# A change to a kernel

A Trainium2 kernel in raw Bass. Each change is traced through the code before it is run; then its result is given, and at the end why.

## The inputs

The reference program's inputs, by name, type and shape:

~~~text
x: float32 [128, 64, 128]
ctx_1024: float32 [128, 64, 128]
mask_1x1xSxS2_ik0: int32 [1, 1, 64, 64]
L0_attn_Wq: float32 [128, 128]
L0_attn_Wk: float32 [128, 128]
L0_attn_Wv: float32 [128, 128]
L0_attn_Wo: float32 [128, 128]
L0_xattn_Wq: float32 [128, 128]
L0_xattn_bq: float32 [128]
L0_xattn_Wk: float32 [128, 128]
L0_xattn_bk: float32 [128]
L0_xattn_Wv: float32 [128, 128]
L0_xattn_bv: float32 [128]
L0_xattn_Wo: float32 [128, 128]
L0_xattn_bo: float32 [128]
L0_ffn_gate_W: float32 [8, 128]
L0_ffn_gate_b: float32 [8]
L0_ffn_wi_W: float32 [512, 128]
L0_ffn_wi_b: float32 [512]
L0_ffn_wo_W: float32 [128, 512]
L0_ffn_wo_b: float32 [128]
L0_ffn_lora_A: float32 [8, 4, 128]
L0_ffn_lora_B: float32 [8, 512, 4]
L1_attn_Wq: float32 [128, 128]
L1_attn_bq: float32 [128]
L1_attn_Wk: float32 [128, 32]
L1_attn_bk: float32 [32]
L1_attn_Wv: float32 [128, 32]
L1_attn_bv: float32 [32]
L1_attn_Wc: float32 [32, 64]
L1_attn_We: float32 [64, 32]
L1_attn_Wo: float32 [128, 128]
L1_attn_bo: float32 [128]
L1_attn_gamma: float32 [128]
L1_attn_beta: float32 [128]
L1_xattn_Wq: float32 [128, 128]
L1_xattn_Wkv: float32 [256, 128]
L1_xattn_Wout: float32 [128, 128]
L1_xattn_lna_g: float32 [128]
L1_xattn_lna_b: float32 [128]
L1_xattn_lnb_g: float32 [8]
L1_xattn_lnb_b: float32 [8]
L1_xattn_Wqh: float32 [8, 8]
L1_xattn_bqh: float32 [8]
L1_xattn_Wkh: float32 [8, 8]
L1_xattn_bkh: float32 [8]
L1_xattn_Wvh: float32 [8, 8]
L1_xattn_bvh: float32 [8]
L1_xattn_theta: float32 []
L1_xattn_threshold: float32 []
L1_xattn_factor: float32 []
L1_xattn_temp: float32 []
L1_ffn_cn_w1: float32 [128, 128]
L1_ffn_cn_b1: float32 [128]
L1_ffn_cn_w2: float32 [128, 64]
L1_ffn_cn_b2: float32 [64]
L1_ffn_cn_w3: float32 [64, 32]
L1_ffn_cn_b3: float32 [32]
L1_ffn_cn_w4: float32 [32, 1]
L1_ffn_cn_b4: float32 [1]
L1_ffn_gc_w1: float32 [128, 64]
L1_ffn_gc_b1: float32 [64]
L1_ffn_gc_w2: float32 [64, 32]
L1_ffn_gc_b2: float32 [32]
L1_ffn_gc_w3: float32 [32, 1]
L1_ffn_gc_b3: float32 [1]
L1_ffn_adaptive_range: float32 [1]
L2_attn_m1_in_w: float32 [512, 128]
L2_attn_m1_conv_w: float32 [256, 4]
L2_attn_m1_conv_b: float32 [256]
L2_attn_m1_xproj_w: float32 [40, 256]
L2_attn_m1_dt_w: float32 [256, 8]
L2_attn_m1_dt_b: float32 [256]
L2_attn_m1_Alog: float32 [256, 16]
L2_attn_m1_D: float32 [256]
L2_attn_m1_out_w: float32 [128, 256]
L2_attn_m2_in_w: float32 [512, 128]
L2_attn_m2_conv_w: float32 [256, 4]
L2_attn_m2_conv_b: float32 [256]
L2_attn_m2_xproj_w: float32 [40, 256]
L2_attn_m2_dt_w: float32 [256, 8]
L2_attn_m2_dt_b: float32 [256]
L2_attn_m2_Alog: float32 [256, 16]
L2_attn_m2_D: float32 [256]
L2_attn_m2_out_w: float32 [128, 256]
L2_attn_norm_g: float32 [128]
L2_attn_norm_b: float32 [128]
L2_attn_ffn_g: float32 [128]
L2_attn_ffn_b: float32 [128]
L2_attn_ff1_w: float32 [512, 128]
L2_attn_ff1_b: float32 [512]
L2_attn_ff2_w: float32 [128, 512]
L2_attn_ff2_b: float32 [128]
L2_xattn_Wq: float32 [128, 512]
L2_xattn_Wk: float32 [128, 512]
L2_xattn_Wv: float32 [128, 512]
L2_xattn_Wo: float32 [512, 128]
L2_xattn_bo: float32 [128]
L2_ffn_w_router: float32 [128]
L2_ffn_W_qkv: float32 [384, 128]
L2_ffn_W_out: float32 [128, 128]
L2_ffn_g1: float32 [128]
L2_ffn_g2: float32 [128]
L2_ffn_W1: float32 [341, 128]
L2_ffn_W2: float32 [341, 128]
L2_ffn_W3: float32 [128, 341]
L3_attn_W_qkv: float32 [128, 4096]
L3_attn_W_out: float32 [2048, 128]
L3_xattn_wq_w: float32 [128, 128]
L3_xattn_wq_b: float32 [128]
L3_xattn_wk_w: float32 [128, 128]
L3_xattn_wk_b: float32 [128]
L3_xattn_wv_w: float32 [128, 128]
L3_xattn_wv_b: float32 [128]
L3_xattn_out_w: float32 [128, 128]
L3_xattn_out_b: float32 [128]
L3_ffn_router_w: float32 [128, 8]
L3_ffn_w1: float32 [8, 128, 256]
L3_ffn_w2: float32 [8, 256, 128]
~~~

## The kernel

This version passes the check below. Parts that the changes do not touch are left out, as marked.

~~~python
import math
from contextlib import ExitStack
import numpy as np
import concourse.bass as bass
from concourse import mybir
from concourse.alu_op_type import AluOpType as ALU
F32 = mybir.dt.float32
BF16 = mybir.dt.bfloat16
I32 = mybir.dt.int32
ACT = mybir.ActivationFunctionType
AX = mybir.AxisListType.X
P = 128
D = 128
S = 64
TPG = 4
# ... lines 16 to 18 left out
class Core:
    def __init__(self, nc, ctx, groups):
        def sb(name, shape, dt=F32):
            return ctx.enter_context(nc.sbuf_tensor(name, shape, dt))
        self.nc, self.NG, self.NT = nc, groups, groups * TPG
        pad = self.NT + 2 * TPG
        self.X = sb("X", [P, pad, D])
        self.Y = sb("Y", [P, pad, D])
        self.MV = sb("MV", [P, pad, 2])
        self.RS = sb("RS", [P, pad])
        self.NM = sb("NM", [P, pad])
# ... lines 30 to 32 left out
        self.ident = sb("ident", [P, P])
        self.ones = sb("ones", [P, P])
class Scope:
    def __init__(self, nc, ctx, name):
        self.nc, self.ctx, self.name = nc, ctx, name
# ... lines 38 to 42 left out
    def sb(self, name, shape, dt=F32):
        return self.ctx.enter_context(self.nc.sbuf_tensor(f"{self.name}_{name}", shape, dt))
    def ps(self, name, shape):
        return self.ctx.enter_context(self.nc.psum_tensor(f"{self.name}_{name}", shape, F32))
    def sem(self, name):
        self.sems.append(self.nc.alloc_semaphore(name=f"{self.name}_{name}"))
        return self.sems[-1]
def bc(ap, shape):
    return ap.to_broadcast(shape)
# ... lines 52 to 54 left out
        sc = Scope(nc, ctx, "load")
        steps = C.NT // ROW_TILES
        loaded, zeroed = sc.sem("loaded"), sc.sem("zeroed")
        x_loaded = [sc.sem(f"x_loaded{n}") for n in range(steps)]
        st = sc.sb("st", [P, ROW_TILES, 6])
        mv = sc.sb("mv", [P, ROW_TILES, 2])
        block = ctx.enter_context(nc.Block())
        @block.sync
        def _(sp):
            for n in range(steps):
                tiles = slice(n * ROW_TILES, (n + 1) * ROW_TILES)
                sp.dma_start(C.X[:, tiles, :], x.rearrange("(n p) d -> p n d", p=P)[:, tiles, :]).then_inc(x_loaded[n], 16)
            sp.dma_start(C.ident[:], constants["ident"]).then_inc(loaded, 16)
        @block.gpsimd
        def _(pool):
            nc.gpsimd.memset(C.Y[:], 0.0).then_inc(zeroed, 1)
            nc.gpsimd.memset(C.ones[:], 1.0).then_inc(zeroed, 1)
            nc.gpsimd.memset(C.X[:, C.NT:, :], 0.0).then_inc(zeroed, 1)
            nc.gpsimd.memset(C.MV[:, C.NT:, :], 0.0).then_inc(zeroed, 1)
        @block.vector
        def _(dve):
            for n in range(steps):
                dve.wait_ge(x_loaded[n], 16)
                row_stats(nc, dve, C, C.X, st, mv, n, ROW_TILES)
                dve.drain()
            dve.wait_ge(loaded, 16)
ROW_TILES = 16
# ... lines 82 to 90 left out
    def __init__(self, C, sc, eps, second=None):
        self.C, self.eps, self.second = C, eps, second
        self.shifted, self.rooted = sc.sem("shifted_var"), sc.sem("rooted_var")
    def dve(self, dve):
        C, nc = self.C, self.C.nc
# ... lines 96 to 114 left out
    def act(self, act):
        for n in range(1 if self.second is None else 2):
            act.wait_ge(self.shifted, n + 1)
            self.C.nc.scalar.activation(self.C.tmp[:], self.C.tmp[:], ACT.Sqrt).then_inc(self.rooted, 1)
class InnerScales:
    def __init__(self, C, sc, eps, mean_square):
        self.C, self.eps, self.mean_square = C, eps, mean_square
        self.shifted, self.rooted = sc.sem("shifted_var"), sc.sem("rooted_var")
    def dve(self, dve):
        C, nc = self.C, self.C.nc
# ... lines 125 to 139 left out
    def act(self, act):
        act.wait_ge(self.shifted, 1)
        self.C.nc.scalar.activation(self.C.tmp[:], self.C.tmp[:], ACT.Sqrt).then_inc(self.rooted, 1)
NH, HD = 16, 8
NB = NH // 2
RG, HR = 4, 4
UT = 2
UPG = TPG // UT
VW = HD + 1
def attn16(C, name, mode, W, kT_dram=None):
    nc = C.nc
    cross, linear, rank = mode in ("ctx", "mask"), mode == "linear", mode == "rank"
    to_y = linear or rank
    with ExitStack() as ctx:
        sc = Scope(nc, ctx, name)
        sb, ps, sem = sc.sb, sc.ps, sc.sem
        wq, wo = sb("wq", [P, D]), sb("wo", [P, D])
        bq, bv = sb("bq", [P, 1]), sb("bv", [P, 1])
        bo = sb("bo", [1, D])
        hmask = sb("hmask", [P, HR])
        bkm = sb("bkm", [P, HR])
        if linear:
            wk, wv = sb("wk", [P, 32]), sb("wv", [P, 32])
            wc, we = sb("wc", [32, S]), sb("we", [S, D])
            bk32, bv32 = sb("bk32", [32, 1]), sb("bv32", [32, 1])
            k32, c64 = sb("k32", [32, 2, GT]), sb("c64", [S, 2, GT])
        else:
            wk, wv = sb("wk", [P, D]), sb("wv", [P, D])
            bk = sb("bk", [P, 1])
# ... lines 169 to 180 left out
            tril = sb("tril", [P, S])
# ... lines 182 to 186 left out
        xn, xnT = sb("xn", [P, TPG, D]), sb("xnT", [P, GT])
# ... lines 188 to 191 left out
        vbd = sb("vbd", [P, SPG, NB, 2, VW])
        s1 = sb("s1", [P, UPG, UT, NH, S])
        mx = sb("mx", [P, UT, NH])
        pT = sb("pT", [P, 2, 4, P])
        rden = sb("rden", [P, UT, NH])
        on, oT = sb("on", [P, UT, D]), sb("oT", [P, UT, P])
        st, mv = sb("st", [P, UT, 6]), sb("mv", [P, TPG, 2])
        ps_s = ps("ps_s", [P, RG, UT * HR * S])
        ps_t = ps("ps_t", [P, 2, 4 * P])
        ps_j = ps("ps_j", [P, GT])
        ps_o = ps("ps_o", [P, 512])
        o_acc = ps_o[:, 0:UT * NH * VW].rearrange("p (t h e) -> p t h e", t=UT, e=VW)
        j_tr = ps_j[:, 0:UT * P].rearrange("p (t q) -> p t q", t=UT)
        j_out = ps_j[:, UT * P:2 * UT * P].rearrange("p (t q) -> p t q", t=UT)
        loaded, prepared = sem("loaded"), sem("prepared")
        kv_loaded = sem("kv_loaded")
        xn_ready, xT_done, xT_ready = sem("xn_ready"), sem("xT_done"), sem("xT_ready")
        q_done, q_ready = sem("q_done"), sem("q_ready")
        k_done, k_ready, v_done, v_ready = sem("k_done"), sem("k_ready"), sem("v_done"), sem("v_ready")
# ... lines 211 to 213 left out
        scores_done, scores_read = sem("scores_done"), sem("scores_read")
        shifted, probs = sem("shifted"), sem("probs")
        pT_done, pT_ready = sem("pT_done"), sem("pT_ready")
        pv_done, on_ready = sem("pv_done"), sem("on_ready")
        oT_done, oT_ready = sem("oT_done"), sem("oT_ready")
        out_done, out_read = sem("out_done"), sem("out_read")
        scales = NormScales(C, sc, 1e-5, 1e-6 if rank else None)
        block = ctx.enter_context(nc.Block())
        loads = [(wq, W["wq"]), (wo, W["wo"]), (wk, W["wk"]), (wv, W["wv"]), (hmask, W["hmask"])]
# ... lines 223 to 240 left out
        n_loaded = 16 * len(loads)
# ... lines 242 to 295 left out
            def turn_output(w):
                pe.wait_ge(on_ready, w + 1)
                for t in range(UT):
                    last = nc.tensor.transpose(j_tr[:, t, :], on[:, t, :], C.ident[:])
                last.then_inc(oT_done, 1)
            def project_output(w):
                pe.wait_ge(oT_ready, w + 1)
                for t in range(UT):
                    last = nc.tensor.matmul(j_out[:, t, :], oT[:, t, :], wo[:], start=True, stop="bo" not in W)
                    if "bo" in W:
                        last = nc.tensor.matmul(j_out[:, t, :], C.ones[0:1, :], bo[0:1, :], start=False, stop=True)
                last.then_inc(out_done, 1)
# ... lines 308 to 395 left out
            def output_copy(w):
                act.wait_ge(oT_done, w + 1)
                if cross:
                    last = nc.scalar.activation(oT[:], j_tr, ACT.Identity, bias=bv[:, 0:1])
                else:
                    last = nc.scalar.activation(oT[:], j_tr, ACT.Copy)
                last.then_inc(oT_ready, 1)
# ... lines 403 to 652 left out
def attn16_table(C, name, mode, W, kT_dram=None):
    nc = C.nc
    rope, mask = mode == "rope", mode == "mask"
    cross = not rope
    UC = UT * P
    USEQ = UT * 2
    last_unit = C.NG * UPG - 1
    with ExitStack() as ctx:
        sc = Scope(nc, ctx, name)
        sb, ps, sem = sc.sb, sc.ps, sc.sem
        wq, wo, wk, wv = (sb(n, [P, D]) for n in ("wq", "wo", "wk", "wv"))
        bq, bk, bv = (sb(n, [P, 1]) for n in ("bq", "bk", "bv"))
        bo = sb("bo", [1, D])
        hmask, table, rep = sb("hmask", [P, HR]), sb("table", [P, NH, S]), sb("rep", [P, P])
# ... lines 667 to 672 left out
        xn, xnT = sb("xn", [P, UT, D]), sb("xnT", [P, 2, UC])
# ... lines 674 to 676 left out
        vbd = sb("vbd", [P, 2, USEQ, NB, 2, VW])
        s1, mx = sb("s1", [P, 2, RG, UT * HR, S]), sb("mx", [P, RG, UT * HR])
        pT = sb("pT", [P, 2 * UT, 4, P])
        rden, on, oT = sb("rden", [P, UT, NH]), sb("on", [P, UT, D]), sb("oT", [P, UT, P])
        st, mv = sb("st", [P, UT, 6]), sb("mv", [P, TPG, 2])
        ps_s, ps_t = ps("ps_s", [P, RG, UT * HR * S]), ps("ps_t", [P, 2, 4 * P])
        ps_a, ps_b = ps("ps_a", [P, 512]), ps("ps_b", [P, 512])
        o_acc = ps_a[:, 0:UT * NH * VW].rearrange("p (t h e) -> p t h e", t=UT, e=VW)
        tiles = lambda a: a.rearrange("p (t q) -> p t q", q=P)
        t_out, t_in, t_on = ps_t[:, 0, 0:UC], ps_t[:, 1, 0:UC], ps_t[:, 1, UC:2 * UC]
        seqs = lambda a: a.rearrange("p (s k) -> p s k", k=S)
        loaded, prepared = sem("loaded"), sem("prepared")
        kv_loaded = [sem("kv_loaded0"), sem("kv_loaded1")]
        xn_ready, xT_done, xT_ready = sem("xn_ready"), sem("xT_done"), sem("xT_ready")
        k_done, k_read, q_done, q_read = sem("k_done"), sem("k_read"), sem("q_done"), sem("q_read")
        kf_ready, kbd_ready, q_ready = sem("kf_ready"), sem("kbd_ready"), q_read if cross else sem("q_ready")
        v_done, vbd_ready = sem("v_done"), sem("vbd_ready")
        scores_done, shifted, exped = sem("scores_done"), sem("shifted"), sem("exped")
        pT_done, pT_ready = sem("pT_done"), sem("pT_ready")
        pv_done, on_ready, oT_done, oT_ready = sem("pv_done"), sem("on_ready"), sem("oT_done"), sem("oT_ready")
        out_done, out_read, begun = sem("out_done"), sem("out_read"), sem("begun")
        scales = NormScales(C, sc, 1e-5)
        block = ctx.enter_context(nc.Block())
        loads = [(wq, W["wq"]), (wo, W["wo"]), (wk, W["wk"]), (wv, W["wv"]), (hmask, W["hmask"]), (table, W["table"])]
# ... lines 701 to 706 left out
        n_loaded = 16 * len(loads)
        n_prepared = 2
# ... lines 709 to 725 left out
        def _(pe):
            pe.wait_ge(loaded, n_loaded)
            pe.wait_ge(prepared, n_prepared)
            def turn_rows(w):
                pe.wait_ge(xn_ready, w + 1)
                for t in range(UT):
                    last = nc.tensor.transpose(t_in[:, t * P:(t + 1) * P], xn[:, t, :], C.ident[:])
                last.then_inc(xT_done, 1)
# ... lines 734 to 749 left out
            def values(w, par):
                pe.wait_ge(k_read, w + 1)
                for s in range(USEQ):
                    for b in range(2):
                        last = nc.tensor.matmul(ps_b[S * b:S * b + S, s * D:(s + 1) * D], kvb[:, par, s * S:(s + 1) * S], wv[:],
                                                start=True, stop=True)
                last.then_inc(v_done, 1)
            def scores(w, par):
# ... lines 758 to 779 left out
            def weigh_values(w, par):
# ... lines 781 to 792 left out
            def turn_output(w):
                pe.wait_ge(on_ready, w + 1)
                for t in range(UT):
                    last = nc.tensor.transpose(t_on[:, t * P:(t + 1) * P], on[:, t, :], C.ident[:])
                last.then_inc(oT_done, 1)
            def project_output(w):
# ... lines 799 to 805 left out
            def slot(w, i, u, weigh=True, project=True):
# ... lines 807 to 860 left out
        def _(act):
# ... lines 862 to 864 left out
            def normalise_rows(w):
                for t in range(UT):
                    n = w * UT + t
                    last = nc.scalar.activation(xn[:, t, :], C.X[:, bass.ds(n, 1), :].rearrange("p a d -> p (a d)"), ACT.Identity,
                                                scale=C.RS[:, bass.ds(n, 1)], bias=C.NM[:, bass.ds(n, 1)])
                last.then_inc(xn_ready, 1)
            def rows_copy(w, par):
                act.wait_ge(xT_done, w + 1)
                nc.scalar.activation(xnT[:, par, :], t_in, ACT.Copy).then_inc(xT_ready, 1)
# ... lines 874 to 890 left out
            def output_copy(w):
                act.wait_ge(oT_done, w + 1)
                if cross:
                    last = nc.scalar.activation(oT[:], tiles(t_on), ACT.Identity, bias=bv[:, 0:1])
                else:
                    last = nc.scalar.activation(oT[:], tiles(t_on), ACT.Copy)
                last.then_inc(oT_ready, 1)
# ... lines 898 to 901 left out
            def slot(w, u, weigh=True):
# ... lines 903 to 937 left out
        def _(pool):
# ... lines 939 to 943 left out
            def rotated(w, par):
                pool.wait_ge(k_read, w + 1)
                pool.sem_inc(begun, 1)
                pool.wait_ge(kbd_ready, w)
                pool.sem_inc(begun, 1)
                nc.gpsimd.tensor_tensor(kf[:], part_k[:, 0, :], part_k[:, 1, :], ALU.add).then_inc(kf_ready, 1)
                pool.wait_ge(q_read, w + 1)
                pool.sem_inc(begun, 1)
                nc.gpsimd.tensor_tensor(qT[:, par, :], part_q[:, 0, :], part_q[:, 1, :], ALU.add).then_inc(q_ready, 1)
            if rope:
                pool.wait_ge(k_read, 1)
                pool.sem_inc(begun, 1)
                nc.gpsimd.tensor_tensor(kf[:], part_k[:, 0, :], part_k[:, 1, :], ALU.add).then_inc(kf_ready, 1)
                pool.wait_ge(q_read, 1)
                pool.sem_inc(begun, 1)
# ... lines 959 to 966 left out
        def _(dve):
            tt, ts = nc.vector.tensor_tensor, nc.vector.tensor_scalar
            scales.dve(dve)
            dve.wait_ge(loaded, n_loaded)
# ... lines 971 to 990 left out
            nc.vector.memset(st[:], 0.0).then_inc(prepared, 1)
            dve.drain()
            def shift(w, par):
                dve.wait_ge(scores_done, w + 1)
# ... lines 995 to 997 left out
                tt(s1[:, par, :, :, :], heads, bc(mx[:].unsqueeze(3), [P, RG, UT * HR, S]), ALU.subtract).then_inc(shifted, 1)
            def normalise(w):
                dve.wait_ge(pv_done, w + 1)
                nc.vector.reciprocal(rden[:], o_acc[:, :, :, HD])
                dve.drain()
                tt(on[:].rearrange("p t (h e) -> p t h e", e=HD), o_acc[:, :, :, 0:HD],
                   bc(rden[:].unsqueeze(3), [P, UT, NH, HD]), ALU.mult).then_inc(on_ready, 1)
            def diagonal_values(w, par):
                dve.wait_ge(v_done, w + 1)
                for e in range(2):
                    r = slice(S * e, S * e + S)
                    last = nc.vector.tensor_copy(vbd[r, par, :, :, e, 0:HD],
                                                 ps_b[r, :].rearrange("p (s n e d) -> p s n e d", s=USEQ, n=NB, e=2)[:, :, :, e, :])
                last.then_inc(vbd_ready, 1)
            def residual(w, i, u):
                dve.wait_ge(out_done, w + 1)
                rows_ = C.X[:, bass.ds(w * UT, UT), :]
                tt(rows_, tiles(t_out), rows_, ALU.add).then_inc(out_read, 1)
# ... lines 1016 to 1032 left out
            def take_queries(w, par, first=False):
# ... lines 1034 to 1040 left out
                else:
                    ts(qT[:, par, :], ps_a[:, 0:UC], bq[:, 0:1], 1.0 if mask else HD ** -0.5, ALU.add, ALU.mult).then_inc(q_read, 1)
            def slot(w, i, u, weigh=True, project=True):
# ... lines 1044 to 1053 left out
            diagonal_values(0, 0)
            take_keys(1)
            take_queries(1, 1)
            slot(0, 0, 0, False, False)
            slot(1, 0, 1, True, False)
            with dve.Fori(1, C.NG) as i:
                for u in range(UPG):
                    slot(i * UPG + u, i, u)
            n = last_unit
# ... lines 1063 to 1068 stand in the diff
        self.xn, self.xnT = sc.sb("xn", [P, TPG, D]), sc.sb("xnT", [P, GT])
        self.xn_ready, self.xT_done, self.xT_ready = sc.sem("xn_ready"), sc.sem("xT_done"), sc.sem("xT_ready")
    def dve(self, j):
        nc = self.nc
        for p in range(TPG):
            n = j * TPG + p
            if self.shift is None:
                last = nc.vector.tensor_scalar(self.xn[:, p, :], self.src[:, n, :], self.scale[:, bass.ds(n, 1)], None,
# ... lines 1077 to 1080 left out
        last.then_inc(self.xn_ready, 1)
    def pe(self, pe, j):
        pe.wait_ge(self.xn_ready, j + 1)
        for p in range(TPG):
            last = self.nc.tensor.transpose(self.bank[:, p * P:(p + 1) * P], self.xn[:, p, :], self.C.ident[:])
        last.then_inc(self.xT_done, 1)
    def act(self, act, j):
        act.wait_ge(self.xT_done, j + 1)
        self.nc.scalar.activation(self.xnT[:], self.bank[:], ACT.Copy).then_inc(self.xT_ready, 1)
# ... lines 1090 to 1099 left out
PAIR = 2 * TPG
def affine_norm(C, name, gamma_d, beta_d):
    nc = C.nc
    with ExitStack() as ctx:
        sc = Scope(nc, ctx, name)
        gamma, beta = sc.sb("gamma", [P, D]), sc.sb("beta", [P, D])
        y = sc.sb("y", [P, 2, PAIR, D])
        st, mv = sc.sb("st", [P, PAIR, 6]), sc.sb("mv", [P, PAIR, 2])
        loaded, begun = sc.sem("loaded"), sc.sem("begun")
        normed, shifted, used = sc.sem("normed"), sc.sem("shifted"), sc.sem("used")
        scales = InnerScales(C, sc, 1e-5, False)
        block = ctx.enter_context(nc.Block())
        steps = C.NT // PAIR
        @block.sync
        def _(sp):
            sp.dma_start(gamma[:], gamma_d[:]).then_inc(loaded, 16)
            sp.dma_start(beta[:], beta_d[:]).then_inc(loaded, 16)
        @block.gpsimd
        def _(pool):
            pool.wait_ge(loaded, 32)
            pool.sem_inc(begun, 1)
            with pool.Fori(0, steps) as i:
                x = C.X[:, bass.ds(i * PAIR, PAIR), :]
                nc.gpsimd.tensor_tensor(x, x, bc(beta[:].unsqueeze(1), [P, PAIR, D]), ALU.add).then_inc(shifted, 1)
        @block.scalar
        def _(act):
            scales.act(act)
            with act.Fori(0, steps // 2) as i:
                for h in range(2):
                    act.wait_ge(used, i * 2 + h + 1)
                    for p in range(PAIR):
                        n = i * (2 * PAIR) + h * PAIR + p
                        last = nc.scalar.activation(y[:, h, p, :], C.Y[:, n, :], ACT.Identity, scale=C.RS2[:, bass.ds(n, 1)],
                                                    bias=C.NM2[:, bass.ds(n, 1)])
                    last.then_inc(normed, 1)
        @block.vector
        def _(dve):
            scales.dve(dve)
            nc.vector.memset(st[:], 0.0).then_inc(used, 1)
# ... lines 1139 to 1152 left out
def gated_ffn(C, name, W):
    nc = C.nc
    F = W["w1"].shape[1]
    chunks = [(f, min(P, F - f)) for f in range(0, F, P)]
    NF = len(chunks)
    with ExitStack() as ctx:
        sc = Scope(nc, ctx, name)
        sb, ps, sem = sc.sb, sc.ps, sc.sem
# ... lines 1161 to 1163 left out
        st, mv = sb("st", [P, TPG, 6]), sb("mv", [P, TPG, 2])
# ... lines 1165 to 1167 left out
        loaded, folded = sem("loaded"), sem("folded")
        gate_done, up_done, gated, hidden = sem("gate_done"), sem("up_done"), sem("gated"), sem("hidden")
        out_done, out_read = sem("out_done"), sem("out_read")
        scales = InnerScales(C, sc, 1e-6, True)
        block = ctx.enter_context(nc.Block())
        @block.sync
        def _(sp):
            for to, of in ((w1[:], W["w1"]), (w2[:], W["w2"]), (g[:], W["g"])):
                sp.dma_start(to, of).then_inc(loaded, 16)
            for c, (f, n) in enumerate(chunks):
                sp.dma_start(w3[0:n, c, :], W["w3"][f:f + n, :]).then_inc(loaded, 16)
        n_loaded = 16 * (3 + NF)
        @block.tensor
        def _(pe):
            pe.wait_ge(loaded, n_loaded)
            pe.wait_ge(folded, 1)
            fr.pe(pe, 0)
            with pe.Fori(0, C.NG) as i:
                pe.wait_ge(fr.xT_ready, i + 1)
# ... lines 1187 to 1229 left out
NE = 8
# ... lines 1231 to 1242 left out
def lora_ffn(C, name, W):
    nc = C.nc
    F = W["wi"].shape[1]
    NF = F // P
    R = W["B"].shape[0] // NF
    RE = R // NE
    with ExitStack() as ctx:
        sc = Scope(nc, ctx, name)
        sb, ps, sem = sc.sb, sc.ps, sc.sem
        wi, wo, ga, lb = sb("wi", [P, F]), sb("wo", [P, NF, D]), sb("ga", [P, NE + R]), sb("lb", [P, P])
        gb, wib, wob, falling = sb("gb", [P, NE]), sb("wib", [P, NF]), sb("wob", [P, D]), sb("falling", [P, NE])
        xn, xnT = sb("xn", [P, TPG, D]), sb("xnT", [P, 2, GT])
# ... lines 1255 to 1258 left out
        st, mv = sb("st", [P, TPG, 6]), sb("mv", [P, TPG, 2])
        ps_j, ps_o = ps("ps_j", [P, GT]), ps("ps_o", [P, GT])
        ps_g, ps_l, ps_h = ps("ps_g", [P, TPG, NE + R]), ps("ps_l", [P, GT]), ps("ps_h", [P, NF, GT])
        loaded = sem("loaded")
        xn_ready, xT_done, xT_ready, biased = (sem(n) for n in ("xn_ready", "xT_done", "xT_ready", "biased"))
        gate_done, low_ready, lowT_done, lowT_ready = (sem(n) for n in ("gate_done", "low_ready", "lowT_done", "lowT_ready"))
        hid_done, out_done, out_read = (sem(n) for n in ("hid_done", "out_done", "out_read"))
        hid_ready = [sem(f"hid_ready{c}") for c in range(NF)]
        begun = sem("begun")
        scales = NormScales(C, sc, 1e-5)
        block = ctx.enter_context(nc.Block())
        loads = [(wi[:], W["wi"]), (wo[:], W["wo"].rearrange("(c p) d -> p c d", p=P)), (ga[:], W["ga"]), (lb[:], W["B"]),
                 (gb[:], W["gb"]), (wib[:], W["wib"]), (wob[:], W["wob"]), (falling[:], W["falling"])]
        n_loaded = 16 * len(loads)
        @block.sync
        def _(sp):
            for to, of in loads:
                sp.dma_start(to, of).then_inc(loaded, 16)
        @block.gpsimd
        def _(pool):
            pool.wait_ge(loaded, n_loaded)
            with pool.Fori(0, C.NG) as i:
                pool.wait_ge(xn_ready, i + 1)
                pool.sem_inc(begun, 1)
                nc.gpsimd.tensor_tensor(rows(C.X, i), rows(C.X, i), bc(wob[:].unsqueeze(1), [P, TPG, D]),
                                        ALU.add).then_inc(biased, 1)
        @block.tensor
        def _(pe):
            pe.wait_ge(loaded, n_loaded)
            def turn_rows(j):
                pe.wait_ge(xn_ready, j + 1)
                for p in range(TPG):
                    last = nc.tensor.transpose(ps_j[:, p * P:(p + 1) * P], xn[:, p, :], C.ident[:])
                last.then_inc(xT_done, 1)
# ... lines 1293 to 1382 left out
def topk_ffn(C, name, W):
    nc = C.nc
    F = W["w1"].shape[2]
    NF = F // P
    with ExitStack() as ctx:
        sc = Scope(nc, ctx, name)
        sb, ps, sem = sc.sb, sc.ps, sc.sem
# ... lines 1390 to 1397 left out
        st, mv = sb("st", [P, TPG, 6]), sb("mv", [P, TPG, 2])
# ... lines 1399 to 1412 left out
        def _(sp):
            for to, of in loads:
                sp.dma_start(to, of).then_inc(loaded, 16)
# ... lines 1416 to 1506 left out
HW = 64
UH = 8
NJ = UH // 2
def attn64(C, name, W, groups_of_heads, q_per_kv, kT_dram=None):
    nc = C.nc
    HG, NK = groups_of_heads, NJ // q_per_kv
    KH = HG * NK
# ... lines 1514 to 1615 left out
            def turn_rows(g):
                pe.wait_ge(xn_ready, g + 1)
                for p in range(TPG):
                    last = nc.tensor.transpose(ps_j[:, p * P:(p + 1) * P], xn[:, p, :], C.ident[:])
                last.then_inc(xT_done, 1)
# ... lines 1621 to 1755 left out
            def normalise_rows(g):
                for p in range(TPG):
                    n = g * TPG + p
                    last = nc.scalar.activation(xn[:, p, :], C.X[:, bass.ds(n, 1), :].rearrange("p a d -> p (a d)"), ACT.Identity,
                                                scale=C.RS[:, bass.ds(n, 1)], bias=C.NM[:, bass.ds(n, 1)])
                last.then_inc(xn_ready, 1)
            def rows_copy(g, gpar):
                act.wait_ge(xT_done, g + 1)
                nc.scalar.activation(xnT[:, gpar, :], ps_j[:], ACT.Copy).then_inc(xT_ready, 1)
# ... lines 1765 to 1770 left out
            def output_copy(x):
                act.wait_ge(oT_done, x + 1)
                nc.scalar.activation(oT[:].rearrange("p t j q -> p t (j q)"), ps_o[:], ACT.Copy).then_inc(oT_ready, 1)
# ... lines 1774 to 1855 left out
            def residual(g):
                dve.wait_ge(out_done, g + 1)
                to = C.X[:, bass.ds(g * TPG, TPG), :]
                nc.vector.tensor_tensor(to, ps_out[:], to, ALU.add).then_inc(out_read, 1)
                dve.drain()
                group_stats(nc, dve, C, C.X, st, mv, g)
# ... lines 1862 to 1881 left out
NST = 2
# ... lines 1883 to 1917 left out
        def _(sp):
            for to, of in loads:
                sp.dma_start(to, of).then_inc(loaded, 16)
# ... lines 1921 to 1996 left out
            def normalise(j):
                for p in range(NST * TPG):
                    n = j * NST * TPG + p
                    last = nc.vector.tensor_scalar(xn[:, p, :], C.X[:, n, :], C.RS[:, bass.ds(n, 1)],
                                                   C.NM[:, bass.ds(n, 1)], ALU.mult, ALU.add)
                last.then_inc(xn_ready, 1)
# ... lines 2003 to 2034 left out
DI, NS, NTAP, DTR = 256, 16, 4, 8
NHF = DI // P
PADW = S + NTAP - 1
def mamba(C, name, W, first, B_rows):
    nc = C.nc
    AHEAD = 3
    SLOTS, CHUNK, BX, HS = 4, 2, 4, 4
# ... lines 2042 to 2272 left out
            def normalise(j):
                for p in range(TPG):
                    n = j * TPG + p
                    last = nc.scalar.activation(xn[:, p, :], C.X[:, n, :], ACT.Identity, scale=C.RS2[:, bass.ds(n, 1)],
                                                bias=C.NM2[:, bass.ds(n, 1)])
                last.then_inc(xn_ready, 1)
# ... lines 2279 to 2470 left out
def gelu_ffn(C, name, W):
    nc = C.nc
    F = W["w1"].shape[1]
    NF = F // P
# ... lines 2475 to 2491 left out
        def _(sp):
            for to, of in loads:
                sp.dma_start(to, of).then_inc(loaded, 16)
# ... lines 2495 to 2541 left out
FT = 16
FW = 8
ITERS = 3
PAIRS = HD // 2
FTILES = 16
# ... lines 2547 to 2549 left out
def focus_block(C, name, ctx_rows, W):
    nc = C.nc
    with ExitStack() as ctx:
# ... lines 2553 to 2618 left out
        def seqs(t):
            return t.rearrange("p (s t) -> p s t", t=FT)
# ... lines 2621 to 3039 left out
        def _(dve):
            tt, ts, stt = nc.vector.tensor_tensor, nc.vector.tensor_scalar, nc.vector.scalar_tensor_tensor
# ... lines 3042 to 3076 left out
            def row_sums(s, src):
                for m in range(FTILES):
                    nc.vector.bn_stats(st[:, m, :], src[:, m, :])
                dve.drain()
                for m in range(FTILES):
                    nc.vector.bn_aggr(mv[:, s, m, :], st[:, m, :])
                dve.drain()
# ... lines 3084 to 3138 left out
            def take_values(ph, n):
                j, _, _ = job(ph, n)
                dve.wait_ge(v_done, j + 1)
# ... lines 3142 to 3145 left out
            def result(ph, n):
# ... lines 3147 to 3150 left out
                tt(got[it % 2][:, ch, :], ps_a[:, 0, :], rden[:], ALU.mult).then_inc(got_ready, 1)
# ... lines 3152 to 3205 left out
            def normal_y(i):
# ... lines 3207 to 3211 left out
                tt(hat[i % 2], ps_t[:, i % 2, :], spread[:, i % 2, :], ALU.mult).then_inc(l_scaled, 1)
                dve.drain()
                ts(hat[i % 2], hat[i % 2], lna_g[:, 0:1], lna_b[:, 0:1], ALU.mult, ALU.add).then_inc(l_hat, 1)
# ... lines 3215 to 3231 left out
            for c in range(FCHUNKS):
                dve.wait_ge(y_done, c + 1)
                tiles = xr[:, 4 * c:4 * c + 4, :]
                tt(tiles, tiles, ps_t[:, c % 2, :].rearrange("p (t d) -> p t d", d=D), ALU.add).then_inc(y_read, 1)
# ... lines 3236 to 3243 left out
def store_x(C, out):
    nc = C.nc
    with ExitStack() as ctx:
        sc = Scope(nc, ctx, "store")
        stored = sc.sem("stored")
        block = ctx.enter_context(nc.Block())
        @block.sync
        def _(sp):
            sp.dma_start(out.rearrange("(n p) d -> p n d", p=P), C.X[:, 0:C.NT, :]).then_inc(stored, 16)
            sp.wait_ge(stored, 16)
def constants():
    c = {"ident": np.eye(P, dtype=np.float32)}
# ... lines 3256 to 3261 stand in the diff
    ang = (pos[:, None] * inv[None, :]).astype(np.float32)
    c["cosT"] = np.tile(np.repeat(np.cos(ang), 2, axis=1).T, (NH, 1)).astype(np.float32)
    c["sinT"] = np.tile(np.repeat(np.sin(ang), 2, axis=1).T, (NH, 1)).astype(np.float32)
    c["falling"] = np.tile(np.arange(NE, 0, -1, dtype=np.float32), (P, 1))
    dist = np.abs(pos[:, None] - pos[None, :])
    def twice(t):
        t = t.astype(np.float32).transpose(1, 0, 2)
        return np.concatenate([t, t])
# ... lines 3270 to 3277 left out
    bias = np.where(rel <= 0, slopes.astype(np.float32)[:, None, None] * rel, np.float32(-BIG))
    bias = bias.reshape(4, 2, 2, 2, S, S).transpose(0, 2, 1, 3, 4, 5).reshape(32, S, S)
# ... lines 3280 to 3302 left out
    own = np.stack([k32[None, :] // FW == quarter[:, None], k32[None, :] // FT == quarter[:, None] // 2], axis=1)
# ... lines 3304 to 3306 left out
def layouts(v):
    t = lambda n: np.ascontiguousarray(v[n].T)
    col = lambda n: np.ascontiguousarray(v[n].reshape(-1, 1))
    row = lambda n: np.ascontiguousarray(v[n].reshape(1, -1))
    rep = lambda n: np.ascontiguousarray(np.broadcast_to(v[n].reshape(1, -1), (P, v[n].size)))
    a = {"x": v["x"].reshape(-1, D), "ctxT": np.ascontiguousarray(v["ctx_1024"].reshape(-1, D).T)}
    for k in ("Wq", "Wk", "Wv", "Wo"):
        a["a0_" + k] = t("L0_attn_" + k)
        a["c0_" + k] = t("L0_xattn_" + k)
# ... lines 3316 to 3323 stand in the diff
    a["a1_bo"] = row("L1_attn_bo")
    a["a1_gamma"], a["a1_beta"] = rep("L1_attn_gamma"), rep("L1_attn_beta")
    qkv = v["L2_ffn_W_qkv"]
    for n, k in enumerate(("Wq", "Wk", "Wv")):
        a["f2_" + k] = np.ascontiguousarray(qkv[n * D:(n + 1) * D].T)
    a["f2_Wo"] = t("L2_ffn_W_out")
    a["f2_wr"] = rep("L2_ffn_w_router")
    a["f2_g1"], a["f2_g2"] = col("L2_ffn_g1"), col("L2_ffn_g2")
# ... lines 3332 to 3400 left out
    a["mask"] = np.concatenate([m, m])
    return a
def pick(A, prefix, /, **names):
    return {k: A[n if n in A else prefix + n][:] for k, n in names.items()}
def blocks(C, A):
    qkvo = dict(wq="Wq", wk="Wk", wv="Wv", wo="Wo", hmask="hmask")
    def l0_attn():
        attn16_table(C, "a0", "rope", pick(A, "a0_", cosT="cosT", sinT="sinT", table="table0", **qkvo))
# ... lines 3409 to 3416 stand in the diff
        gated_ffn(C, "g2", pick(A, "f2_", w1="w1", w2="w2", w3="w3", g="g2"))
    def l0_ffn():
        lora_ffn(C, "f0", pick(A, "f0_", wi="wi", wo="wo", ga="ga", B="B", gb="gb", wib="wib", wob="wob", falling="falling"))
    def l3_ffn():
        topk_ffn(C, "f3", pick(A, "f3_", wr="wr", w1="w1", w2="w2", falling="falling"))
    def l1_xattn():
        names = ["w_q", "w_k", "w_v", "w_kh", "w_vh", "w_out", "w_qhT", "w_khT", "b_qh", "b_kh", "b_vh", "lna_g", "lna_b", "lnb_g",
                 "lnb_b", "theta", "temp", "thr", "factor", "base", "place", "hmask", "centre", "mean8", "centre_row", "mean_row",
# ... lines 3425 to 3429 left out
    def l2_attn():
        names = ("in_w", "taps", "conv_b", "xp", "dt_w", "dt_b", "A", "D", "out_w", "pick_row", "flip", "g", "be")
        for d in ("m1", "m2"):
            B_rows = C.nc.dram_tensor(d + "_B_rows", (2, NS, GT), F32, kind="Internal").ap()
# ... lines 3434 to 3452 left out
def kernel(**inputs):
# ... lines 3454 to 3458 left out
    A = {k[3:]: nc.dram_tensor(k, a.shape, mybir.dt.from_np(a.dtype), kind="ExternalInput").ap() for k, a in arrays.items()}
# ... lines 3460 to 3464 left out
~~~

## The check

Each version is built for the chip and then run in the instruction-level simulator with its race detector on. The run must end, and the outputs must be finite and agree with the reference within bounds. A version can fail by a data race, a semaphore race, a deadlock, NaN or inf, wrong values, a read of memory that it has not written, or a refusal by the build. The simulator fills memory that was never written with NaN and refuses most reads of bytes that still belong to an earlier tile.

## Change 1, to the kernel above

~~~diff
--- before.py
+++ after.py
@@ -1063,6 +1063,302 @@
             normalise(n)
             residual(n - 1, C.NG - 1, 0)
             residual(n, C.NG - 1, 1)
+def attn16_linear(C, name, W):
+    nc = C.nc
+    UC = UT * P
+    USEQ = UT * 2
+    NP = HR // 2
+    last_unit = C.NG * UPG - 1
+    with ExitStack() as ctx:
+        sc = Scope(nc, ctx, name)
+        sb, ps, sem = sc.sb, sc.ps, sc.sem
+        wq, wo, we = sb("wq", [P, D]), sb("wo", [P, D]), sb("we", [S, D])
+        wkT, wvT, wcT = sb("wkT", [32, P]), sb("wvT", [32, P]), sb("wcT", [S, 32])
+        bq, bk32, bv32 = sb("bq", [P, 1]), sb("bk32", [32, 1]), sb("bv32", [32, 1])
+        bo, hmask, triu = sb("bo", [P, D]), sb("hmask", [P, HR]), sb("triu", [P, S])
+        both, bv32w = sb("both", [32, D]), sb("bv32w", [32, P])
+        wk, wv, bk, bv = sb("wk", [P, D]), sb("wv", [P, D]), sb("bk", [P, 1]), sb("bv", [P, D])
+        xn, xnT = sb("xn", [P, 2, UT, D]), sb("xnT", [P, 2, UC])
+        above, expo, feat = sb("above", [P, 2, UC]), sb("expo", [P, 2, UC]), sb("feat", [P, 2, 2, UC])
+        qbd = sb("qbd", [P, 2, USEQ, HR, S])
+        vbd = sb("vbd", [P, 2, USEQ, NB, 2, VW])
+        s1 = sb("s1", [P, 2, RG, USEQ * NP, S])
+        rden, on, oT = sb("rden", [P, UT, NH]), sb("on", [P, UT, D]), sb("oT", [P, UT, P])
+        st, mv = sb("st", [P, UT, 6]), sb("mv", [P, TPG, 2])
+        ps_s, ps_a, ps_b = ps("ps_s", [P, RG, 512]), ps("ps_a", [P, 2, UC]), ps("ps_b", [P, 512])
+        ps_c, ps_t = ps("ps_c", [P, 512]), ps("ps_t", [P, 512])
+        o_acc = ps_c[:, 0:UT * NH * VW].rearrange("p (t h e) -> p t h e", t=UT, e=VW)
+        tiles = lambda a: a.rearrange("p (t q) -> p t q", q=P)
+        t_in, t_on = ps_a[:, 0, :], ps_t[:, 0:UC]
+        seqs = lambda a: a.rearrange("p (s k) -> p s k", k=S)
+        loaded, prepared, folded, read = sem("loaded"), sem("prepared"), sem("folded"), sem("read")
+        xn_ready, xT_done, xT_ready = sem("xn_ready"), sem("xT_done"), sem("xT_ready")
+        p_done, p_read, f_ready, qbd_ready = sem("p_done"), sem("p_read"), sem("f_ready"), sem("qbd_ready")
+        v_done, vbd_ready, base_ready = sem("v_done"), sem("vbd_ready"), sem("base_ready")
+        scores_done, masked = sem("scores_done"), sem("masked")
+        pv_done, on_ready, oT_done, oT_ready = sem("pv_done"), sem("on_ready"), sem("oT_done"), sem("oT_ready")
+        out_done, out_read, scaled, begun = sem("out_done"), sem("out_read"), sem("scaled"), sem("begun")
+        scales = NormScales(C, sc, 1e-5)
+        block = ctx.enter_context(nc.Block())
+        loads = [(we, W["we"]), (wcT, W["wcT"]), (wkT, W["wkT"]), (wvT, W["wvT"]), (bk32, W["bk"]), (bv32, W["bv"]),
+                 (wq, W["wq"]), (bq, W["bq"]), (hmask, W["hmask"]), (triu, W["triu"]), (wo, W["wo"]), (bo, bc(W["bo"], [P, D]))]
+        n_loaded = 16 * len(loads)
+        n_prepared = 2
+        @block.sync
+        def _(sp):
+            for to, of in loads:
+                sp.dma_start(to[:], of).then_inc(loaded, 16)
+        @block.tensor
+        def _(pe):
+            pe.wait_ge(loaded, n_loaded)
+            nc.tensor.matmul(ps_s[0:32, 0, 0:D], wcT[:], we[:], start=True, stop=True).then_inc(folded, 1)
+            pe.wait_ge(read, 1)
+            nc.tensor.matmul(ps_s[:, 1, 0:D], wkT[:], both[:], start=True, stop=True)
+            nc.tensor.matmul(ps_s[:, 2, 0:D], wvT[:], both[:], start=True, stop=True)
+            nc.tensor.matmul(ps_s[:, 3, 0:1], both[:], bk32[:], start=True, stop=True)
+            nc.tensor.matmul(ps_s[:, 3, D:2 * D], bv32w[:], both[:], start=True, stop=True).then_inc(folded, 1)
+            pe.wait_ge(prepared, n_prepared)
+            def turn_rows(w, par, first=False):
+                pe.wait_ge(xn_ready, w + 1)
+                if not first:
+                    pe.wait_ge(p_read, w)
+                for t in range(UT):
+                    last = nc.tensor.transpose(t_in[:, t * P:(t + 1) * P], xn[:, par, t, :], C.ident[:])
+                last.then_inc(xT_done, 1)
+            def queries_keys(w, par):
+                pe.wait_ge(xT_ready, w + 1)
+                nc.tensor.matmul(ps_a[:, 0, :], wq[:], xnT[:, par, :], start=True, stop=True)
+                nc.tensor.matmul(ps_a[:, 1, :], wk[:], xnT[:, par, :], start=True, stop=True).then_inc(p_done, 1)
+            def values(w, par, first=False):
+                if not first:
+                    pe.wait_ge(vbd_ready, w)
+                for s in range(USEQ):
+                    for e in range(2):
+                        last = nc.tensor.matmul(ps_b[S * e:S * e + S, s * D:(s + 1) * D], xnT[:, par, s * S:(s + 1) * S], wv[:],
+                                                start=True, stop=True)
+                last.then_inc(v_done, 1)
+            def scores(w, par):
+                pe.wait_ge(qbd_ready, w + 1)
+                for s in range(USEQ):
+                    for e in range(2):
+                        for g in range(RG):
+                            r = slice(32 * g, 32 * g + 32)
+                            last = nc.tensor.matmul(
+                                ps_s[S * e:S * e + S, g, s * NP * S:(s + 1) * NP * S].rearrange("p (n q) -> p n q", q=S),
+                                feat[r, par, 1, s * S:(s + 1) * S],
+                                qbd[r, par, s, :, :].rearrange("p (n e) q -> p n e q", e=2)[:, :, e, :], start=True, stop=True)
+                last.then_inc(scores_done, 1)
+            def weigh_values(w, par):
+                pe.wait_ge(masked, w + 1)
+                pe.wait_ge(vbd_ready, w + 1)
+                for s in range(USEQ):
+                    t, b = s // 2, s % 2
+                    for n in range(NB):
+                        last = nc.tensor.matmul(o_acc[S * b:S * b + S, t, 2 * n:2 * n + 2, :].rearrange("p h v -> p (h v)"),
+                                                s1[:, par, n // NP, s * NP + n % NP, :],
+                                                vbd[:, par, s, n, :, :].rearrange("p e v -> p (e v)"), start=True, stop=True)
+                last.then_inc(pv_done, 1)
+            def turn_output(w):
+                pe.wait_ge(on_ready, w + 1)
+                for t in range(UT):
+                    last = nc.tensor.transpose(t_on[:, t * P:(t + 1) * P], on[:, t, :], C.ident[:])
+                last.then_inc(oT_done, 1)
+            def project_output(w):
+                pe.wait_ge(oT_ready, w + 1)
+                for t in range(UT):
+                    last = nc.tensor.matmul(t_on[:, t * P:(t + 1) * P], oT[:, t, :], wo[:], start=True, stop=True)
+                last.then_inc(out_done, 1)
+            def slot(w, u, weigh=True, project=True):
+                if weigh:
+                    if project:
+                        pe.wait_ge(on_ready, w - 1)
+                    weigh_values(w - 1, 1 - u)
+                queries_keys(w + 2, u)
+                pe.wait_ge(masked, w + 1)
+                scores(w + 1, 1 - u)
+                if weigh:
+                    if project:
+                        pe.wait_ge(out_read, w - 1)
+                    turn_output(w - 1)
+                values(w + 1, 1 - u)
+                turn_rows(w + 3, 1 - u)
+                if weigh:
+                    project_output(w - 1)
+            turn_rows(0, 0, True)
+            queries_keys(0, 0)
+            values(0, 0, True)
+            turn_rows(1, 1)
+            queries_keys(1, 1)
+            turn_rows(2, 0)
+            scores(0, 0)
+            slot(0, 0, False, False)
+            slot(1, 1, True, False)
+            with pe.Fori(1, C.NG) as i:
+                for u in range(UPG):
+                    slot(i * UPG + u, u)
+            n = last_unit
+            pe.wait_ge(on_ready, n)
+            weigh_values(n, 1)
+            pe.wait_ge(out_read, n)
+            turn_output(n)
+            project_output(n)
+        @block.scalar
+        def _(act):
+            scales.act(act)
+            def normalise_rows(w, par, first=False):
+                if not first:
+                    act.wait_ge(base_ready, w - 1)
+                for t in range(UT):
+                    n = w * UT + t
+                    last = nc.scalar.activation(xn[:, par, t, :], C.X[:, bass.ds(n, 1), :].rearrange("p a d -> p (a d)"), ACT.Identity,
+                                                scale=C.RS[:, bass.ds(n, 1)], bias=C.NM[:, bass.ds(n, 1)])
+                last.then_inc(xn_ready, 1)
+            def rows_copy(w, par):
+                act.wait_ge(xT_done, w + 1)
+                nc.scalar.activation(xnT[:, par, :], t_in, ACT.Copy).then_inc(xT_ready, 1)
+            def features(w, first=False):
+                act.wait_ge(p_done, w + 1)
+                if not first:
+                    act.wait_ge(f_ready, w)
+                for n, bias in enumerate((bq, bk)):
+                    nc.scalar.activation(expo[:, n, :], ps_a[:, n, :], ACT.Exp, bias=bias[:, 0:1])
+                    last = nc.scalar.activation(above[:, n, :], ps_a[:, n, :], ACT.Relu, bias=bias[:, 0:1])
+                last.then_inc(p_read, 1)
+            def output_copy(w):
+                act.wait_ge(oT_done, w + 1)
+                nc.scalar.activation(oT[:], tiles(t_on), ACT.Copy).then_inc(oT_ready, 1)
+            def slot(w, u, weigh=True):
+                features(w + 2)
+                if weigh:
+                    output_copy(w - 1)
+                normalise_rows(w + 4, u)
+                rows_copy(w + 3, 1 - u)
+            act.wait_ge(scaled, 1)
+            normalise_rows(0, 0, True)
+            act.wait_ge(prepared, n_prepared)
+            rows_copy(0, 0)
+            normalise_rows(1, 1, True)
+            features(0, True)
+            rows_copy(1, 1)
+            normalise_rows(2, 0)
+            features(1)
+            rows_copy(2, 0)
+            normalise_rows(3, 1)
+            slot(0, 0, False)
+            slot(1, 1)
+            with act.Fori(1, C.NG) as i:
+                for u in range(UPG):
+                    slot(i * UPG + u, u)
+            output_copy(last_unit)
+        @block.gpsimd
+        def _(pool):
+            nc.gpsimd.memset(vbd[:], 0.0)
+            pool.drain()
+            for e in range(2):
+                last = nc.gpsimd.memset(vbd[S * e:S * e + S, :, :, :, e, HD:VW], 1.0)
+            last.then_inc(prepared, 1)
+            def base_rows(w, par):
+                pool.wait_ge(xn_ready, w + 1)
+                pool.sem_inc(begun, 1)
+                nc.gpsimd.tensor_tensor(C.Y[:, bass.ds(w * UT, UT), :], xn[:, par, :, :], bc(bo[:].unsqueeze(1), [P, UT, D]),
+                                        ALU.add).then_inc(base_ready, 1)
+            def join_features(w, par, first=False):
+                pool.wait_ge(p_read, w + 1)
+                pool.sem_inc(begun, 1)
+                nc.gpsimd.tensor_scalar(expo[:], expo[:], 1.0, None, ALU.min)
+                pool.drain()
+                nc.gpsimd.tensor_tensor(feat[:, par, :, :], expo[:], above[:], ALU.add).then_inc(f_ready, 1)
+                pool.drain()
+                nc.gpsimd.tensor_tensor(qbd[:, par, :, :, :], bc(seqs(feat[:, par, 0, :]).unsqueeze(2), [P, USEQ, HR, S]),
+                                        bc(hmask[:].unsqueeze(1).unsqueeze(3), [P, USEQ, HR, S]),
+                                        ALU.mult).then_inc(qbd_ready, 1)
+            def slot(w, u):
+                base_rows(w + 3, 1 - u)
+                pool.wait_ge(scores_done, w + 1)
+                join_features(w + 2, u)
+            pool.drain()
+            pool.wait_ge(loaded, n_loaded)
+            base_rows(0, 0)
+            base_rows(1, 1)
+            join_features(0, 0)
+            base_rows(2, 0)
+            join_features(1, 1)
+            slot(0, 0)
+            slot(1, 1)
+            with pool.Fori(1, C.NG) as i:
+                for u in range(UPG):
+                    slot(i * UPG + u, u)
+        @block.vector
+        def _(dve):
+            tt, ts = nc.vector.tensor_tensor, nc.vector.tensor_scalar
+            scales.dve(dve)
+            nc.vector.memset(mv[:], 0.0).then_inc(scaled, 1)
+            nc.vector.memset(st[:], 0.0)
+            dve.wait_ge(loaded, n_loaded)
+            nc.vector.tensor_copy(bv32w[:], bc(bv32[:], [32, P]))
+            dve.wait_ge(folded, 1)
+            nc.vector.tensor_copy(both[:], ps_s[0:32, 0, 0:D]).then_inc(read, 1)
+            dve.wait_ge(folded, 2)
+            nc.vector.tensor_copy(wk[:], ps_s[:, 1, 0:D])
+            nc.vector.tensor_copy(wv[:], ps_s[:, 2, 0:D])
+            nc.vector.tensor_copy(bk[:], ps_s[:, 3, 0:1])
+            nc.vector.tensor_copy(bv[:], ps_s[:, 3, D:2 * D]).then_inc(prepared, 1)
+            dve.drain()
+            def mask(w, par):
+                dve.wait_ge(scores_done, w + 1)
+                tt(s1[:, par, :, :, :], ps_s[:].rearrange("p g (x q) -> p g x q", q=S),
+                   bc(triu[:].unsqueeze(1).unsqueeze(1), [P, RG, USEQ * NP, S]), ALU.mult).then_inc(masked, 1)
+            def diagonal_values(w, par):
+                dve.wait_ge(v_done, w + 1)
+                for e in range(2):
+                    r = slice(S * e, S * e + S)
+                    own = ps_b[r, :].rearrange("p (s n e d) -> p s n e d", s=USEQ, n=NB, e=2)[:, :, :, e, :]
+                    bias = bv[r, :].rearrange("p (n e d) -> p n e d", n=NB, e=2)[:, :, e, :]
+                    last = tt(vbd[r, par, :, :, e, 0:HD], own, bc(bias.unsqueeze(1), [S, USEQ, NB, HD]), ALU.add)
+                last.then_inc(vbd_ready, 1)
+            def normalise(w):
+                dve.wait_ge(pv_done, w + 1)
+                ts(rden[:], o_acc[:, :, :, HD], 1e-6, None, ALU.add)
+                dve.drain()
+                nc.vector.reciprocal(rden[:], rden[:])
+                dve.drain()
+                tt(on[:].rearrange("p t (h e) -> p t h e", e=HD), o_acc[:, :, :, 0:HD],
+                   bc(rden[:].unsqueeze(3), [P, UT, NH, HD]), ALU.mult).then_inc(on_ready, 1)
+            def residual(w):
+                dve.wait_ge(base_ready, w + 1)
+                dve.wait_ge(out_done, w + 1)
+                rows_ = C.Y[:, bass.ds(w * UT, UT), :]
+                tt(rows_, tiles(t_on), rows_, ALU.add).then_inc(out_read, 1)
+                dve.drain()
+            def row_sums(w, i, u):
+                for t in range(UT):
+                    nc.vector.bn_stats(st[:, t, :], C.Y[:, bass.ds(w * UT + t, 1), :].rearrange("p a d -> p (a d)"))
+                dve.drain()
+                for t in range(UT):
+                    nc.vector.bn_aggr(mv[:, u * UT + t, :], st[:, t, :])
+                if u == UPG - 1:
+                    dve.drain()
+                    nc.vector.tensor_copy(C.MV[:, bass.ds(i * TPG, TPG), :], mv[:])
+            def slot(w, i, u, weigh=True, project=True):
+                mask(w, u)
+                if weigh:
+                    normalise(w - 1)
+                if project:
+                    residual(w - 2)
+                diagonal_values(w, u)
+                if project:
+                    row_sums(w - 2, i - 1, u)
+            slot(0, 0, 0, False, False)
+            slot(1, 0, 1, True, False)
+            with dve.Fori(1, C.NG) as i:
+                for u in range(UPG):
+                    slot(i * UPG + u, i, u)
+            n = last_unit
+            residual(n - 1)
+            normalise(n)
+            row_sums(n - 1, C.NG - 1, 0)
+            residual(n)
+            row_sums(n, C.NG - 1, 1)
 class Front:
     def __init__(self, C, sc, bank, src, scale, shift):
         self.C, self.nc, self.bank, self.src, self.scale, self.shift = C, C.nc, bank, src, scale, shift
@@ -3256,6 +3552,7 @@
     pos = np.arange(S, dtype=np.float32)
     lower = np.tril(np.ones((S, S), np.float32))
     c["tril"] = np.concatenate([lower, lower])
+    c["triu"] = np.concatenate([lower.T, lower.T])
     row = np.arange(P)
     c["hmask"] = (row[:, None] // HD % HR == np.arange(HR)[None, :]).astype(np.float32)
     inv = (1.0 / 10000.0 ** (np.arange(0, HD, 2, dtype=np.float32) / HD)).astype(np.float32)
@@ -3316,8 +3613,10 @@
     for k in ("bq", "bk", "bv"):
         a["c0_" + k] = col("L0_xattn_" + k)
     a["c0_bo"] = row("L0_xattn_bo")
-    for k in ("Wq", "Wk", "Wv", "Wc", "Wo"):
+    for k in ("Wq", "Wo"):
         a["a1_" + k] = v["L1_attn_" + k]
+    for k in ("Wk", "Wv", "Wc"):
+        a[f"a1_{k}T"] = t("L1_attn_" + k)
     a["a1_We"] = np.ascontiguousarray(np.repeat(v["L1_attn_We"].reshape(S, 4, 1, HD), NH // 4, axis=2).reshape(S, D))
     for k in ("bq", "bk", "bv"):
         a["a1_" + k] = col("L1_attn_" + k)
@@ -3409,8 +3708,8 @@
     def l0_xattn():
         attn16_table(C, "c0", "ctx", pick(A, "c0_", bq="bq", bk="bk", bv="bv", bo="bo", table="table1", **qkvo), A["ctxT"])
     def l1_attn():
-        attn16(C, "a1", "linear", pick(A, "a1_", bq="bq", bk="bk", bv="bv", bo="bo", wc="Wc", we="We", tril="tril",
-                                       **qkvo))
+        attn16_linear(C, "a1", pick(A, "a1_", wq="Wq", wo="Wo", wkT="WkT", wvT="WvT", wcT="WcT", we="We", bq="bq", bk="bk", bv="bv",
+                                    bo="bo", hmask="hmask", triu="triu"))
         affine_norm(C, "a1n", A["a1_gamma"], A["a1_beta"])
     def l2_ffn():
         attn16(C, "f2", "rank", pick(A, "f2_", g1="g1", wr="wr", tril="tril", **qkvo))
~~~

### Trace

1. The diff in order.
- New `attn16_linear`: its own SBUF tiles; PSUM `ps_s` (4 banks) and `ps_a`, `ps_b`, `ps_c`, `ps_t` (one bank each); 24 semaphores plus the two of `NormScales`; five engine programs.
- `c["triu"]`: a new constant, `lower.T` stacked twice.
- `layouts`: `a1_Wk`, `a1_Wv` and `a1_Wc` become `a1_WkT`, `a1_WvT` and `a1_WcT`.
- `l1_attn`: calls the new function with the new names.

2. Names and space. `pick` finds `WkT`, `WvT`, `WcT` under the prefix `a1_` and `triu` among the constants, as it does `tril`. PSUM: 4+1+1+1+1 = 8 banks; `ps_a` is 2*256*4 = 2048 bytes, exactly one bank. The largest SBUF tile, `s1`, is 2*4*8*64*4 = 16384 bytes, equal to `s1` in the table version, and the others are small. The 12 loads give 192, which is `n_loaded`; every wait on `loaded` takes that full total.

3. Folding of weights. `wcT` [64,32] as lhsT with `we` [64,128] gives Wc@We [32,128]. Then `wkT` [32,128] with `both` gives Wk@both, the bias `both.T@bk32` is [128,1], and `bv32w` repeats bv32 so every row of `bv` holds the folded bias. Who writes `bv32w` before the PE reads it? The DVE copy stands before the copy that raises `read`, and PE waits `read` at 1. Results go to banks 1, 2 and 3 while bank 0 was already read. Bank 3 takes two start=True groups on disjoint columns; a start clears bits, not data, and nothing accumulates later, as the Trainium skill's PSUM page states. DVE waits `folded` at 2.

4. `prepared`: one increment from Pool, one from DVE, and both waiters need 2. Can DVE write `vbd` before the Pool memset, as it never waits `prepared`? `diagonal_values(0,0)` waits `v_done` 1, and PE issues `values(0,0)` only after `prepared` 2. This closes. The ones columns follow the full memset across `pool.drain()`.

5. Prologue counts. PE `turn_rows(0)`, then `queries_keys(0)` waits `xT_ready` 1; ACT copies after `xT_done` 1. `turn_rows(1)` needs `p_read` 1, given by `features(0)` after `p_done` 1. `turn_rows(2)` needs `xn_ready` 3 and `p_read` 2; `features(1)` needs `f_ready` 1, from Pool `join_features(0)` after `p_read` 1. `normalise_rows(2)` needs `base_ready` 1, which Pool gives on `xn_ready` 1. `scores(0)` needs `qbd_ready` 1. No cycle.

6. Slot 0. PE `queries_keys(2)` has `xT_ready` 3; `masked` 1 comes from `mask(0)`; `scores(1)` needs `qbd_ready` 2, from the Pool prologue; `values(1)` needs `vbd_ready` 1 from DVE slot 0. `turn_rows(3)` needs `xn_ready` 4 and `p_read` 3; `features(2)` needs `f_ready` 2. All are supplied earlier.

7. Middle slot w=6. PE: `on_ready` 5 and `masked` 6 come from DVE slot 5; `vbd_ready` 6 too. `queries_keys(8)` needs `xT_ready` 9, ACT slot 5. `masked` 7 needs `scores_done` 7, PE slot 5. `out_read` 5 is `residual(4)` in DVE slot 6, which needs `out_done` 5 from PE slot 5. ACT `output_copy(5)` needs `oT_done` 6, which needs `on_ready` 6, which needs `pv_done` 6, issued first in PE slot 6. Pool `join_features(8)` needs `scores_done` 7 and `p_read` 9. It runs through.

8. Is `ps_a` overwritten early? The transpose for 9 follows `p_read` 9, raised by the last activation over both halves of unit 8. `queries_keys(8)` follows the copy of `t_in`. `ps_b`: `values(7)` waits `vbd_ready` 7. `ps_c`: `weigh_values(5)` waits `on_ready` 5, after `normalise(4)`. `ps_t`: `turn_output(5)` waits `out_read` 5; projection overwrites `t_on` only after `oT_ready`.

9. SBUF reuse.
- `xn[0]` for unit 10: `base_ready` 9 covers `base_rows(8)`, and `xT_done` 9 was awaited in `rows_copy(8)`.
- `xnT[1]` for unit 9: its readers `queries_keys(7)` and `values(7)` precede `turn_rows(9)`; matmuls complete in program order by the skill's TensorE page, so `xT_done` 10 covers them.
- `feat` and `qbd` parity 0 for unit 8: `scores_done` 7 covers `scores(6)`. `expo` and `above`: ACT waits `f_ready`, raised after the add that reads them; the qbd product reads only `feat`.
- `s1[0]` by `mask(6)`: `normalise(4)` in slot 5 waited `pv_done` 5. `vbd` likewise. `on` and `oT`: `pv_done` 6 follows `turn_output(4)`, `oT_done` 6 follows `project_output(4)`.

10. Pool hazards. The cores do not synchronise across instructions, yet min, add and product have drains between them and each stays in its own partitions. GpSimd touches no PSUM. `begun` is never awaited.

11. Row tiles. `scores` uses K=32 at rows 32g and writes bank g only, so different row tiles never share a bank; halves e are different column tiles.

12. Mathematics. `scores` gives [key, query] at partition 64e. `triu[k,q]` is 1 for q >= k, which is causal. Pair n = 2g+n' uses heads 4g+2n'+e, matching `2*n:2*n+2`, and `vbd` is block diagonal. min(exp,1)+relu is elu+1. The denominator column plus 1e-6 is inverted with drains between. Y = xn + bo + projection; the old form of the residual is in lines left out.

13. Dimensions. `diagonal_values` uses [64,4,8,8] on all three operands, with one PSUM input. `mask` has 8 blocks of 64 per bank. `bc(W["bo"], [P, D])` repeats a DRAM source with step 0, which DMA allows.

14. Ends. `last_unit` is odd, so `weigh_values(n, 1)` is right. `normalise_rows(last+4)` touches tile NT+7, inside NT+8; X and MV there are zeroed in load. How RS and NM pads are filled is in left-out lines. `base_rows(last+3)` writes Y up to NT+5. The epilogue has `out_read` n from `residual(n-1)`, after the last slot's projection. `row_sums(n-2, i-1, 1)` lands in group (n-2)//2 = i-1, and the drain in `residual` precedes its reads.

15. Weighing. No order, count or bank breaks in any trip traced. The riskiest access is the rewrite of `expo` and `above` by ACT while Pool joins features; `act.wait_ge(f_ready, w)` closes it. Remaining risk is the unseen old residual form, the pad columns of RS and NM, and the broadcast load. A pass is forecast.

Verdict before the run: it passes the check (chance of passing: 82 in 100).

### Result

The version passed the check. It also gave the right result on a Trainium2 chip.

## Why change 1 passed

A near version failed with a data race:

~~~text
RaceCondition: Single-core race (core 0)
WRITE(a1_vbd) without proper synchronization with prior op READ(a1_vbd) which is PE instruction #6276, but this WRITE is only synchronized with PE instructions through #6275.
Prior Instruction I-2880 :  PE Matmult wait:S[a1_vbd_ready]>=1 out=[dt.float32@a1_ps_c_set:[[512, 64], [1, 18]]] in=[dt.float32@a1_vbd_set:[[1152, 128], [1, 18]], dt.float32@a1_s1_set:[[4096, 128], [1, 64]]] start_tensor_calc=True stop_tensor_calc=True tile_size=(128, 64) tile_position=(0, 0) 
[cut]
~~~

From that version to this one (the hunks that bear on the fault; 8 others are left out):

~~~diff
--- before.py
+++ after.py
@@ -1170,27 +1170,24 @@
                 last.then_inc(out_done, 1)
             def slot(w, u, weigh=True, project=True):
-                pe.wait_ge(xT_ready, w + 2)
-                values(w + 1, 1 - u)
-                if project:
-                    project_output(w - 2)
                 if weigh:
                     if project:
                         pe.wait_ge(on_ready, w - 1)
                     weigh_values(w - 1, 1 - u)
-                pe.wait_ge(xT_ready, w + 3)
-                turn_rows(w + 3, 1 - u)
+                queries_keys(w + 2, u)
                 pe.wait_ge(masked, w + 1)
                 scores(w + 1, 1 - u)
-                queries_keys(w + 2, u)
                 if weigh:
                     if project:
                         pe.wait_ge(out_read, w - 1)
                     turn_output(w - 1)
-            turn_rows(0, 0)
-            queries_keys(0, 0, True)
+                values(w + 1, 1 - u)
+                turn_rows(w + 3, 1 - u)
+                if weigh:
+                    project_output(w - 1)
+            turn_rows(0, 0, True)
+            queries_keys(0, 0)
             values(0, 0, True)
             turn_rows(1, 1)
             queries_keys(1, 1)
-            pe.wait_ge(xT_ready, 2)
             turn_rows(2, 0)
             scores(0, 0)
@@ -1346,10 +1342,11 @@
             def slot(w, i, u, weigh=True, project=True):
                 mask(w, u)
-                diagonal_values(w + 1, 1 - u)
-                if project:
-                    residual(w - 2, i - 1, u)
                 if weigh:
                     normalise(w - 1)
-            diagonal_values(0, 0)
+                if project:
+                    residual(w - 2)
+                diagonal_values(w, u)
+                if project:
+                    row_sums(w - 2, i - 1, u)
             slot(0, 0, 0, False, False)
             slot(1, 0, 1, True, False)
~~~

The tightest reuse is `vbd`, which has two parities: `diagonal_values(w, u)` overwrites what `weigh_values(w - 2)` read. Among the things that order it are these two. DVE `slot` runs `normalise(w - 1)` before `diagonal_values(w, u)`, and its `dve.wait_ge(pv_done, w + 1)` has by then covered `weigh_values(w - 1)`. PE `slot` also issues `values(w + 1, 1 - u)` after `weigh_values(w - 1, 1 - u)`, so `v_done` itself implies the reads are over; the Trainium skill's TensorE page says matmuls complete in program order.

The near version had neither. PE `slot` began with `values(w + 1, 1 - u)`, and DVE ran `diagonal_values(w + 1, 1 - u)` before `normalise(w - 1)`. In its slot 1, the write for unit 2 (parity 0) waits only for `v_done` 3, raised before `weigh_values(0)` reads parity 0. The message fits: the read is a Matmult into `a1_ps_c` waiting `a1_vbd_ready`>=1, the first of `weigh_values(0)`, #6276, while the write is ordered only through #6275, likely the last matmul of `values(2)`. The message does not name the writer; `diagonal_values(2, 0)` is likely. The deciding rule comes from the code: a write to a reused parity whose last reader is on another engine must follow a semaphore raised after that reader.

The trace in hindsight. The forecast was right. Step 9 decided it: "`normalise(4)` in slot 5 waited `pv_done` 5. `vbd` likewise." This is true, since `pv_done` 5 is raised by `weigh_values(4)`, the last reader of parity 0 before unit 6. It is brief, and omits that `values(6)` also follows `weigh_values(4)` on PE. Step 15 ranks `expo` and `above` as riskiest; the near version's race was on `vbd`, so the thinnest closure covered the place that had actually broken. Step 12 (old residual form) and step 14 (pads of RS and NM) rested on left-out lines; the pass settles both for this check, along with the broadcast load of step 13.

To carry over. When a software pipeline over two-parity buffers is reordered, take each overwrite and check that the semaphore it has waited for is raised after the last reader of that same parity. A producer's `done` semaphore, raised by a compute instruction such as a matmul, covers that reader if the reader is a compute instruction issued earlier on the same in-order engine, and not if it is issued later there.
